# A change to a kernel

A Trainium2 kernel in raw Bass. Each change is traced through the code before it is run; then its result is given, and at the end why.

## The inputs

From the reference program:

~~~python
kernel_name = 'mk_macaron_d1_jaxref_r8_9af496'
~~~

The reference program's inputs, by name, type and shape:

~~~text
L0_attn_x: float32 [16, 256, 128]
L0_attn_W_in: float32 [256, 128]
L0_attn_conv_w: float32 [128, 1, 5]
L0_attn_conv_b: float32 [128]
L0_attn_a_param: float32 [128]
L0_attn_W_out: float32 [128, 128]
L0_attn_ln_w: float32 [128]
L0_attn_ln_b: float32 [128]
L0_ffn_router_weight: float32 [32, 128]
L0_ffn_router_bias: float32 [32]
L0_ffn_gate_w: float32 [32, 64, 128]
L0_ffn_up_w: float32 [32, 64, 128]
L0_ffn_down_w: float32 [32, 128, 64]
L0_ffn_shared_gate_w: float32 [128, 128]
L0_ffn_shared_up_w: float32 [128, 128]
L0_ffn_shared_down_w: float32 [128, 128]
~~~

## The kernel

This version passes the check below. Parts that the changes do not touch are left out, as marked.

~~~python
from contextlib import ExitStack
import concourse.bass as bass
from concourse import mybir
F32 = mybir.dt.float32
F32R = mybir.dt.float32r
I32 = mybir.dt.int32
ALU = mybir.AluOpType
ACT = mybir.ActivationFunctionType
AX = mybir.AxisListType
P = 128
SEQS, SEQ = 16, 256
BLK = 512
NBLK = SEQS * SEQ // BLK
TT = BLK // P
SB = BLK // SEQ
E, I = 32, 64
NPAIR = E * I // P
NT = NPAIR + 1
NG, PG = 4, E // 4
GTOP, TOP = 2, 4
SCALE = 2.5
K = 5
PADK = K // 2
EPS = 1e-5
FAR, GONE = -2.0e38, -3.0e38
LAG = 3
ORDER = [(1, 0), (1, 1), (1, 2)] + [f for b in range(NBLK - 3) for f in ((4, b), (1, b + 3))]
ORDER += [(4, NBLK - 3), (4, NBLK - 2), (4, NBLK - 1)]
RING = 3
BANKS = 2
NBATCH = 14
def pair_tile(q):
    return 4 + 12 * (q // 4) + q % 4
SHARED = 52
def gate_tile(j):
    return pair_tile(j - 1) if j else SHARED
def up_tile(j):
    return gate_tile(j) + (4 if j else 1)
def down_tile(j):
    return gate_tile(j) + (8 if j else 2)
CHUNKS = ((0, 2), (2, 6), (6, 11), (11, 16))
def chunk_of(q):
    return next(c for c, (lo, hi) in enumerate(CHUNKS) if lo <= q < hi)
WIN_G, WIN_V, WOUT, WROUTER = 0, 1, 2, 3
class Steps:
    def __init__(self, engine, sem, base):
        self.engine, self.sem, self.base, self.n = engine, sem, base, 0
    def done(self, instruction):
        instruction.then_inc(self.sem, 1)
        self.n += 1
    def wait(self):
        self.engine.wait_ge(self.sem, self.base + self.n)
def macaron_kernel(nc, x, W_in, conv_w, conv_b, a_param, W_out, ln_w, ln_b, router_w, router_b,
# ... lines 54 to 56 left out
    with ExitStack() as ctx:
        def sb(name, shape, dt=F32):
            return ctx.enter_context(nc.sbuf_tensor(name, shape, dt))
        def psum(name):
            return ctx.enter_context(nc.psum_tensor(name, [P, BLK], F32))
        def sem(name):
            return ctx.enter_context(nc.semaphore(name))
# ... lines 64 to 67 left out
        mixed = psum("mixed")
        routed = psum("routed")
        side_td = side[:, :].rearrange("p (t d) -> p t d", t=TT)
        side_te = side_td[:, :, 0:E]
        raw = sb("raw", [P, NPAIR * 4, P])
        wb = raw[:, :, :].rearrange("p (q c) d -> p q (c d)", q=NPAIR)
        wT_hbm = nc.dram_tensor("wT_hbm", [E, BLK], F32, kind="Internal").ap()
# ... lines 75 to 80 left out
        hold = sb("hold", [P, 7])
        beat_at = sb("beat_at", [P, NG, NG])
        bias_b = sb("bias_b", [P, E])
        lnw_b = sb("lnw_b", [P, P])
# ... lines 85 to 94 left out
        weighted = [sb("weighted0", [P, BLK]), sb("weighted1", [P, BLK])]
        hid = [sb(f"hid{n}", [P, BLK]) for n in range(RING)]
        hid_hi = [sb(f"hid_hi{n}", [P, BLK], F32R) for n in range(RING)]
        hid_lo = [sb(f"hid_lo{n}", [P, BLK], F32R) for n in range(RING)]
        LN = (1, 2, 3, 4)
        stats = {k: sb(f"stats{k}", [P, TT, 6]) for k in LN}
        meanvar = {k: sb(f"meanvar{k}", [P, TT, 2]) for k in LN}
        var_eps = {k: sb(f"var_eps{k}", [P, TT]) for k in LN}
        neg_mean = {k: sb(f"neg_mean{k}", [P, TT]) for k in LN}
# ... lines 104 to 109 left out
        def spare(k, b):
            return k == 1 and b == 1 or k == 4 and b % 2 == 1
        def hi_of(k, b):
            return spare_xT[0][:, :] if spare(k, b) else xT_hi[k][:, :]
        def lo_of(k, b):
            return spare_xT[1][:, :] if spare(k, b) else xT_lo[k][:, :]
        x_ln = sb("x_ln", [P, TT, P])
        x_res = sb("x_res", [P, TT, P])
        x1 = sb("x1", [P, TT, P])
        x1_b = sb("x1_b", [P, TT, P])
        x2 = [sb(f"x2_{n}", [P, TT, P]) for n in range(3)]
        x3 = sb("x3", [P, TT, P])
        ffn_sb = {k: sb(f"ffn_sb{k}", [P, BLK]) for k in (1, 4)}
        ffn_half = sb("ffn_half", [P, TT, P])
        gate_t = sb("gate_t", [P, BLK])
        val_pad = sb("val_pad", [P, SB, SEQ + 2 * PADK])
        conv = mixed[:, :].rearrange("p (s t) -> p s t", s=SB)
        y = sb("y", [P, BLK])
        y_hi = sb("y_hi", [P, BLK], F32R)
        y_lo = sb("y_lo", [P, BLK], F32R)
        res = sb("res", [P, TT, P])
        scaled = sb("scaled", [P, TT, P])
        tiny = sb("tiny", [P, TT, E])
        logit = sb("logit", [P, TT, E])
        logit_silu = sb("logit_silu", [P, TT, E])
        logit_inv = routed[:, 256:384].rearrange("p (t e) -> p t e", t=TT)
        score = routed[:, 0:128].rearrange("p (t e) -> p t e", t=TT)
        biased = routed[:, 128:256].rearrange("p (t e) -> p t e", t=TT)
        best1 = sb("best1", [P, TT * NG])
        is_best = sb("is_best", [P, TT, E])
        others = sb("others", [P, TT, E])
        n_best = sb("n_best", [P, TT * NG])
        far_single = sb("far_single", [P, TT * NG])
        best1_tied = sb("best1_tied", [P, TT * NG])
        best_other = sb("best_other", [P, TT * NG])
        best2 = sb("best2", [P, TT * NG])
        gsum = sb("gsum", [P, TT, NG])
        gdiff = sb("gdiff", [P, TT, NG * NG])
        beats = sb("beats", [P, TT * NG, NG])
        grank = sb("grank", [P, TT * NG])
        gmask = sb("gmask", [P, TT * NG], I32)
        masked = sb("masked", [P, TT, E + TOP])
        top8 = sb("top8", [P, TT, 8])
        replaced = sb("replaced", [P, TT, E + TOP])
        chosen = sb("chosen", [P, TT, E + 1])
        wsum = sb("wsum", [P, TT])
        winv = routed[:, 384:384 + TT]
        w_tok = sb("w_tok", [P, E, TT])
        wT = {k: sb(f"wT{k}", [P, P]) for k in (1, 4)}
        raw_loaded = [sem(f"raw_loaded{n}") for n in range(NBATCH)]
        vec_loaded = sem("vec_loaded")
        pool_const = sem("pool_const")
        dve_const = sem("dve_const")
        a_done = sem("a_done")
        w_transposed = sem("w_transposed")
        w_hi_done = sem("w_hi_done")
        w_lo_done = sem("w_lo_done")
        wT_stored = sem("wT_stored")
        wb_loaded = [sem(f"wb_loaded{c}") for c in range(len(CHUNKS))]
        gate_ready = sem("gate_ready")
        up_ready = sem("up_ready")
        silu_done = sem("silu_done")
        weighted_done = sem("weighted_done")
        hid_done = sem("hid_done")
# ... lines 174 to 186 left out
        logit_silu_done = {k: sem(f"logit_silu_done{k}") for k in (1, 4)}
        route = {k: sem(f"route{k}") for k in (1, 4)}
        route_transposed = {k: sem(f"route_transposed{k}") for k in (1, 4)}
        wT_done = {k: sem(f"wT_done{k}") for k in (1, 4)}
        x_ln_loaded = sem("x_ln_loaded")
        x_res_loaded = sem("x_res_loaded")
        mix_gate_ready = sem("mix_gate_ready")
        mix_gate_done = sem("mix_gate_done")
        mix_val_ready = sem("mix_val_ready")
        mix_val_done = sem("mix_val_done")
        mix = sem("mix")
        first_tap_done = sem("first_tap_done")
        halved_done = sem("halved_done")
        y_hi_done = sem("y_hi_done")
        y_lo_done = sem("y_lo_done")
        mix_out_ready = sem("mix_out_ready")
        res_done = sem("res_done")
        x1_b_done = sem("x1_b_done")
        scaled_done = sem("scaled_done")
        x2_done = sem("x2_done")
        x3_free = sem("x3_free")
        def at(table, b):
            return [(name, slot, b) for name, slot in table.items()]
        FIRST = {"norm 1": 0, "normalise 1": 0, "transpose 1": 2, "xT high 1": 2, "xT low 1": 2.5, "router 1": 3,
                 "logits 1": 3.5, "silu logits 1": 4, "route 1": (4.5, 5, 5.5, 6, 6.5, 7, 7.5, 8, 9, 9.5, 10),
                 "weights 1": 12}
        NEXT = {"stats 1": 11.5, "meanvar 1": 12, "norm 1": 13, "normalise 1": 14}
        PREPARE = {"transpose 1": 1, "xT high 1": 1, "xT low 1": 1.5, "router 1": 2, "logits 1": 2.5,
                   "silu logits 1": 3, "route 1": (4, 4.5, 5.5, 6, 6.5, 7, 8, 8.5, 9, 9.5, 10), "weights 1": 12}
        CHAIN = {"copy ffn 1": 2, "transpose ffn 1": 3, "add ffn 1": 3.5, "stats 2": 4, "meanvar 2": 4,
                 "norm 2": 4, "normalise 2": 5, "add ln_b": 9, "transpose 2": 7, "xT high 2": 7,
                 "xT low 2": 7.5, "mixer gate": 9, "tanh gate": 9, "mixer value": 10, "copy value": 10,
                 "conv": (11, 11.5, 12, 12.5, 13, 13.5), "y high": 14, "y low": 14,
                 "mixer out": 16, "mixer sum": 16.5}
        NORM4 = {"stats 3": 0, "meanvar 3": 0.5, "norm 3": 1, "normalise 3": 2, "scale 3": 3, "x2": 4.5, "stats 4": 5,
                 "meanvar 4": 5, "norm 4": 6, "normalise 4": 7, "transpose 4": 14, "xT high 4": 14, "xT low 4": 14.5}
        ROUTE4 = {"router 4": 1, "logits 4": 1.5, "silu logits 4": 2,
                  "route 4": (2.5, 3.5, 5.5, 6, 6.5, 7, 8, 8.5, 9, 9.5, 10.5), "weights 4": 12}
        OUTPUT = {"copy ffn 4": 2, "transpose ffn 4": 3, "halve ffn": 3, "add ffn 4": 6}
        PREPARE2 = {"stats 1": 0.5, "meanvar 1": 0.5, "norm 1": 1, "normalise 1": 2, "transpose 1": 4, "xT high 1": 4,
                    "xT low 1": 4.5, "router 1": 5, "logits 1": 5.5, "silu logits 1": 6,
                    "route 1": (6.5, 7, 7.5, 8, 8.5, 9, 9.5, 10, 10.5, 11, 11.5), "weights 1": 13}
        NORM4_0 = {**NORM4, "transpose 4": 8, "xT high 4": 8, "xT low 4": 8.5, "scale 3": 2, "x2": 3, "stats 4": 3.5,
                   "meanvar 4": 3.5, "norm 4": 4, "normalise 4": 5}
        ROUTE4_0 = {"router 4": 9, "logits 4": 9.5, "silu logits 4": 10,
                    "route 4": (10.5, 11, 11.5, 12, 12.5, 13, 13.5, 14, 14.5, 15, 15.5), "weights 4": 16}
        CHAIN1 = {**CHAIN, "transpose 2": 10, "xT high 2": 10, "xT low 2": 10.5, "mixer gate": 12, "tanh gate": 12,
                  "mixer value": 13, "copy value": 13, "conv": (16, 16, 16.5, 16.5, 16.5, 16.5)}
        REST1 = {}
        for step in ("y high", "y low", "mixer out", "mixer sum"):
            del CHAIN1[step]
        REST1 = {"y high": 1, "y low": 1, "mixer out": 4, "mixer sum": 4.5, "stats 3": 10.5}
        NORM4_1 = {"meanvar 3": 10.5, "norm 3": 11, "normalise 3": 12, "scale 3": 13, "x2": 14.5,
                   "stats 4": 15, "meanvar 4": 15, "norm 4": 16, "normalise 4": 16}
        XT4_1 = {"transpose 4": 1, "xT high 4": 1, "xT low 4": 1.5}
        ROUTE4_1 = {"router 4": 2, "logits 4": 2.5, "silu logits 4": 3,
                    "route 4": (3.5, 4, 5.5, 6, 6.5, 7, 8, 8.5, 9, 9.5, 10.5), "weights 4": 12}
        NORM4_7 = {"stats 3": 0, "meanvar 3": 0, "norm 3": 0, "normalise 3": 1, "scale 3": 1, "x2": 2, "stats 4": 2.5,
                   "meanvar 4": 2.5, "norm 4": 3, "normalise 4": 4, "transpose 4": 6, "xT high 4": 6, "xT low 4": 6.5}
        ROUTE4_7 = {"router 4": 7, "logits 4": 7.5, "silu logits 4": 8,
                    "route 4": (8.5, 9, 9.5, 10, 10.5, 11, 11, 11.5, 12, 12.5, 12.5), "weights 4": 14}
        def steps_beside(k, b):
            if (k, b) == (1, 0):
                return at(FIRST, 1)
            if (k, b) == (1, 1):
                return at(CHAIN, 0) + at(PREPARE2, 2)
            if (k, b) == (1, 2):
                return at(NORM4_0, 0) + at(ROUTE4_0, 0) + at(CHAIN1, 1) + at(NEXT, 3)
            if (k, b) == (4, 0):
                return at(REST1, 1) + at(NORM4_1, 1) + at({**CHAIN, "add ln_b": 16}, 2) + at(PREPARE, 3)
            if (k, b) == (1, 3):
                return at(XT4_1, 1) + at(ROUTE4_1, 1) + at(NORM4, 2) + at(OUTPUT, 0) + at(NEXT, 4)
            if (k, b) == (4, NBLK - 3):
                return at(CHAIN, NBLK - 1) + at(ROUTE4, NBLK - 2)
            if (k, b) == (4, NBLK - 2):
                return at(NORM4_7, NBLK - 1) + at(ROUTE4_7, NBLK - 1) + at(OUTPUT, NBLK - 3)
            if (k, b) == (4, NBLK - 1):
                return at(OUTPUT, NBLK - 2)
            if k == 1:
                return (at(NORM4, b - 1) + at(ROUTE4, b - 2) + at(OUTPUT, b - 3)
                        + (at(NEXT, b + 1) if b < NBLK - 1 else []))
            return at(CHAIN, b + 2) + at(PREPARE, b + 3)
        def due(steps, name, slot):
            return [b for step, when, b in steps if step == name and when == slot]
        def parts_due(steps, name, slot):
            return [(part, b) for step, when, b in steps if step == name
                    for part, part_slot in enumerate(when) if part_slot == slot]
        PARTS = 11
        ROUTE = 26
        LOGITS_READ = 2
        MIX = K + 1
        block = ctx.enter_context(nc.Block())
        setup_banks = [gate_ps[0], gate_ps[1], up_ps[0], up_ps[1]]
        def setup_bank(n):
            return setup_banks[n % len(setup_banks)][:, :]
        def first_tile(k, b):
            return ORDER.index((k, b)) * NT
        def first_pair(k, b):
            return ORDER.index((k, b)) * NPAIR
        @block.sync
        def _(sp):
            def load_x_ln(b):
                if b > 0:
                    sp.wait_ge(ln_normed[1], b)
                sp.dma_start(x_ln[:, :, :], x_blk[b]).then_inc(x_ln_loaded, 16)
            def load_x_res(b):
                if b > 0:
                    sp.wait_ge(ffn_added[1], b)
                sp.dma_start(x_res[:, :, :], x_blk[b]).then_inc(x_res_loaded, 16)
            def broadcast_weights(k, b):
                u = ORDER.index((k, b))
                sp.wait_ge(wT_done[k], b + 1)
                if u == 0:
                    sp.wait_ge(w_transposed, NBATCH)
                else:
                    for loaded in wb_loaded:
                        sp.wait_ge(loaded, u * 32)
# ... lines 304 to 312 left out
            def store(b):
                sp.wait_ge(ffn_added[4], b + 1)
                sp.dma_start(out_blk[b], x3[:, :, :]).then_inc(x3_free, 16)
# ... lines 316 to 324 left out
            for q in range(4):
# ... lines 326 to 331 left out
                if q == 0:
                    sp.dma_start(bias_b[:, :], router_b.partition_broadcast(P)).then_inc(vec_loaded, 16)
                    sp.dma_start(lnw_b[:, :], ln_w.partition_broadcast(P)).then_inc(vec_loaded, 16)
                    sp.dma_start(lnb_b[:, :], ln_b.partition_broadcast(P)).then_inc(vec_loaded, 16)
                    sp.dma_start(taps[:, :], conv_w.rearrange("d o k -> d (o k)")).then_inc(vec_loaded, 16)
                    sp.dma_start(cbias[:, :], conv_b.unsqueeze(1)).then_inc(vec_loaded, 16)
# ... lines 338 to 342 left out
            for u, (k, m) in enumerate(ORDER):
# ... lines 344 to 350 left out
                elif k == 1:
                    store(m - 3)
                elif m < NBLK - 4:
                    load_x_ln(m + 4)
                    load_x_res(m + 3)
                elif m == NBLK - 4:
                    load_x_res(NBLK - 1)
                elif m > NBLK - 3:
                    store(m - 1)
                if u + 1 < len(ORDER):
                    broadcast_weights(*ORDER[u + 1])
            store(NBLK - 1)
            sp.wait_ge(x3_free, 16 + 16 * NBLK)
        @block.gpsimd
        def _(pool):
            def hidden_low(k, b, j):
                n = first_tile(k, b) + j
                s = n % RING
                pool.wait_ge(hid_hi_done, n + 1)
                for half in range(2):
                    cols = slice(half * SEQ, half * SEQ + SEQ)
                    last = nc.gpsimd.tensor_tensor(hid_lo[s][:, cols], hid[s][:, cols],
                                                   hid_hi[s][:, cols].bitcast(F32), ALU.subtract)
                last.then_inc(hid_lo_done, 1)
            def norm_scale(k, b):
                st = Steps(pool, ln_scale[k], b * 4)
                pool.wait_ge(ln_stats[k], b * 2 + 2)
                st.done(nc.gpsimd.tensor_tensor(neg_mean[k][:, :], zeros[:, 0:TT], meanvar[k][:, :, 0],
                                                ALU.subtract))
                st.done(nc.gpsimd.tensor_tensor(var_eps[k][:, :], meanvar[k][:, :, 1], eps[:, :], ALU.add))
                st.wait()
                st.done(nc.gpsimd.tensor_tensor(rstd[k][:, :], var_eps[k][:, :], neg_half[:, :], ALU.pow))
                st.wait()
                st.done(nc.gpsimd.tensor_tensor(shift[k][:, :], neg_mean[k][:, :], rstd[k][:, :], ALU.mult))
            def output_add(b):
                pool.wait_ge(halved_done, b + 1)
                pool.wait_ge(x3_free, 16 + b * 16)
                nc.gpsimd.tensor_tensor(x3[:, :, :], ffn_half[:, :, :], x2[b % 3][:, :, :], ALU.add)\
                  .then_inc(ffn_added[4], 1)
            def unit(k, m):
                steps = steps_beside(k, m)
                for j in range(NT):
# ... lines 393 to 405 left out
                    for b in due(steps, "add ln_b", j):
                        bc = lnb_b[:, :].unsqueeze(1).broadcast_to([P, TT, P])
                        if b > 0:
                            pool.wait_ge(x2_done, b)
                        nc.gpsimd.tensor_tensor(x1_b[:, :, :], x1[:, :, :], bc, ALU.add).then_inc(x1_b_done, 1)
                    for b in due(steps, "y low", j):
                        pool.wait_ge(y_hi_done, b + 1)
# ... lines 413 to 428 left out
            const.done(nc.gpsimd.affine_select(
                out=beat_at[:, :, :], in_=zeros[:, 0:NG * NG].rearrange("p (g h) -> p g h", g=NG),
                fill=1e-37, compare_op=ALU.is_gt, base=0, pattern=[[1, NG], [-1, NG]], channel_multiplier=0))
            assert const.n == 5
            pool.wait_ge(vec_loaded, 16 * 6)
            for k, m in ORDER:
                unit(k, m)
            output_add(NBLK - 1)
        @block.scalar
        def _(act):
            def weight_high(n):
                act.wait_ge(w_transposed, n + 1)
                nc.scalar.activation(wt_hi[:, 4 * n:4 * n + 4, :].rearrange("p n c -> p (n c)"),
                                     setup_bank(n), ACT.Copy).then_inc(w_hi_done, 1)
            def silu_tile(k, b, j):
                n = first_tile(k, b) + j
                act.wait_ge(gate_ready, n + 1)
                if j == 0 and n > 0:
                    act.wait_ge(hid_done, n - NT + 1)
                bank = gate_ps[n % BANKS]
                nc.scalar.activation(bank[:, :] if j else silu_sb[:, :], bank[:, :], ACT.Silu).then_inc(silu_done, 1)
            def hidden_high(k, b, j):
                n = first_tile(k, b) + j
                s = n % RING
                act.wait_ge(hid_done, n + 1)
                if n >= RING:
                    act.wait_ge(down_done, n - RING + 1)
                nc.scalar.activation(hid_hi[s][:, :], hid[s][:, :], ACT.Copy).then_inc(hid_hi_done, 1)
            def ffn_copy(k, b):
                act.wait_ge(down_done, first_tile(k, b) + NT)
                nc.scalar.activation(ffn_sb[k][:, :], down_ps[:, :], ACT.Copy).then_inc(ffn_copied[k], 1)
            def halve_ffn(b):
                act.wait_ge(ffn_transposed[4], b + 1)
                if b > 0:
                    act.wait_ge(ffn_added[4], b)
                nc.scalar.activation(ffn_half[:, :, :], side_td, ACT.Copy, scale=0.5).then_inc(halved_done, 1)
            def xT_high(k, b):
                act.wait_ge(xn_transposed[k], b + 1)
                nc.scalar.activation(hi_of(k, b), side[:, :], ACT.Copy).then_inc(xT_hi_done[k], 1)
            def silu_logits(k, b):
                act.wait_ge(route[k], b * ROUTE + 2)
                nc.scalar.activation(logit_silu[:, :, :], logit[:, :, :], ACT.Silu)\
                  .then_inc(logit_silu_done[k], 1)
            def wT_copy(k, b):
                act.wait_ge(route_transposed[k], b + 1)
                u = ORDER.index((k, b))
                if u > 0:
                    act.wait_ge(wT_stored, u * 16)
                nc.scalar.activation(wT[k][:, :], side[:, 0:P], ACT.Copy).then_inc(wT_done[k], 1)
            def normalise(k, b, src):
                act.wait_ge(ln_scale[k], b * 4 + 4)
                if k == 2 and b > 0:
                    act.wait_ge(res_done, b)
                for t in range(TT):
                    last = nc.scalar.activation(normed[k][:, t, :], src[:, t, :], ACT.Identity,
                                                bias=shift[k][:, t:t + 1], scale=rstd[k][:, t:t + 1])
                last.then_inc(ln_normed[k], 1)
            def unit(k, m, before):
                steps = steps_beside(k, m)
                for j in range(NT):
                    silu_tile(k, m, j)
                    if j == 0:
                        if before is not None:
                            hidden_high(*before, NT - 1)
                    else:
                        hidden_high(k, m, j - 1)
                    for b in due(steps, "normalise 3", j):
                        normalise(3, b, res)
                    for b in due(steps, "copy ffn 4", j):
                        ffn_copy(4, b)
                    for b in due(steps, "halve ffn", j):
                        halve_ffn(b)
                    for b in due(steps, "normalise 1", j):
                        normalise(1, b, x_ln)
                    for b in due(steps, "xT high 1", j):
                        xT_high(1, b)
                    for b in due(steps, "copy ffn 1", j):
                        ffn_copy(1, b)
                    for b in due(steps, "silu logits 1", j):
                        silu_logits(1, b)
                    for b in due(steps, "normalise 4", j):
                        normalise(4, b, x2[b % 3])
                    for b in due(steps, "normalise 2", j):
                        normalise(2, b, x1)
                    for b in due(steps, "xT high 4", j):
                        xT_high(4, b)
                    for b in due(steps, "xT high 2", j):
                        xT_high(2, b)
                    for b in due(steps, "silu logits 4", j):
                        silu_logits(4, b)
                    for b in due(steps, "tanh gate", j):
                        act.wait_ge(mix_gate_ready, b + 1)
                        nc.scalar.activation(gate_t[:, :], side[:, :], ACT.Tanh, scale=0.5)\
                          .then_inc(mix_gate_done, 1)
                    for b in due(steps, "copy value", j):
                        act.wait_ge(mix_val_ready, b + 1)
                        nc.scalar.activation(val_pad[:, :, PADK:PADK + SEQ],
                                             side[:, :].rearrange("p (s t) -> p s t", s=SB), ACT.Copy)\
                          .then_inc(mix_val_done, 1)
                        act.wait_ge(mix_val_done, b + 1)
                        if b > 0:
                            act.wait_ge(mix, b * MIX)
                        nc.scalar.activation(conv, val_pad[:, :, 0:SEQ], ACT.Identity,
                                             bias=cbias_half[:, 0:1], scale=taps_half[:, 0:1])\
                          .then_inc(first_tap_done, 1)
                    for b in due(steps, "y high", j):
                        act.wait_ge(mix, b * MIX + MIX)
                        nc.scalar.activation(y_hi[:, :], y[:, :], ACT.Copy).then_inc(y_hi_done, 1)
                    for b in due(steps, "weights 1", j):
                        wT_copy(1, b)
                    for b in due(steps, "weights 4", j):
                        wT_copy(4, b)
            act.wait_ge(pool_const, 1)
            nc.scalar.activation(silu_sb[:, 0:1], zeros[:, 0:1], ACT.Silu)
            for n in range(NBATCH):
                weight_high(n)
                if n == 0:
                    normalise(1, 0, x_ln)
                if n == 1:
                    xT_high(1, 0)
                    act.wait_ge(ln_normed[1], 1)
                    act.dma_start(x_ln[:, :, :], x_blk[1]).then_inc(x_ln_loaded, 16)
                if n == 3:
                    silu_logits(1, 0)
                if n == 6:
                    act.wait_ge(vec_loaded, 16 * 6)
                    nc.scalar.activation(a_tanh[:, :], a_raw[:, :], ACT.Tanh).then_inc(a_done, 1)
            wT_copy(1, 0)
            for u, (k, m) in enumerate(ORDER):
                unit(k, m, ORDER[u - 1] if u else None)
            hidden_high(4, NBLK - 1, NT - 1)
            ffn_copy(4, NBLK - 1)
            halve_ffn(NBLK - 1)
        @block.vector
        def _(dve):
            V = nc.vector
            def weight_low(n):
                dve.wait_ge(w_hi_done, n + 1)
                V.tensor_tensor(wt_lo[:, 4 * n:4 * n + 4, :].rearrange("p n c -> p (n c)"), setup_bank(n),
                                wt_hi[:, 4 * n:4 * n + 4, :].rearrange("p n c -> p (n c)").bitcast(F32),
                                ALU.subtract).then_inc(w_lo_done, 1)
            def weigh_tile(k, b, j):
                n = first_tile(k, b) + j
                dve.wait_ge(silu_done, n + 1)
                dve.wait_ge(wb_loaded[chunk_of(j - 1)], n // NT * 32 + 32)
                V.tensor_tensor(weighted[j % 2][:, :], gate_ps[n % BANKS][:, :], wb[:, j - 1, :], ALU.mult)\
                 .then_inc(weighted_done, 1)
            def hidden_tile(k, b, j):
                n = first_tile(k, b) + j
                dve.wait_ge(up_ready, n + 1)
                if j:
                    dve.wait_ge(weighted_done, first_pair(k, b) + j)
                else:
                    dve.wait_ge(silu_done, n + 1)
                if n >= RING:
                    dve.wait_ge(hid_lo_done, n - RING + 1)
                factor = weighted[j % 2] if j else silu_sb
                V.tensor_tensor(hid[n % RING][:, :], factor[:, :], up_ps[n % BANKS][:, :], ALU.mult)\
                 .then_inc(hid_done, 1)
            def norm_stats(k, src):
                for t in range(TT):
                    last = V.bn_stats(stats[k][:, t, :], src[:, t, :])
                last.then_inc(ln_stats[k], 1)
            def norm_meanvar(k, b):
                dve.wait_ge(ln_stats[k], b * 2 + 1)
                V.memset(hold[:, k:k + 1], 0.0)
                for t in range(TT):
                    last = V.bn_aggr(meanvar[k][:, t, :], stats[k][:, t, :])
                last.then_inc(ln_stats[k], 1)
            def xT_low(k, b):
                dve.wait_ge(xT_hi_done[k], b + 1)
                V.tensor_tensor(lo_of(k, b), side[:, :], hi_of(k, b).bitcast(F32), ALU.subtract)\
                 .then_inc(xT_lo_done[k], 1)
            def route_logits(k, b, st):
                dve.wait_ge(logits_ready[k], b + 1)
                st.done(V.tensor_scalar(tiny[:, :, :], side_te, -1e-9, 1e-8, ALU.is_ge, ALU.mult))
                st.wait()
                st.done(V.tensor_tensor(logit[:, :, :], tiny[:, :, :], side_te, ALU.add))
                st.wait()
                st.done(V.reciprocal(logit_inv[:, :, :], logit[:, :, :]))
                st.wait()
            def route_part(k, b, st, part):
                if part == 0:
# ... lines 612 to 615 left out
                    st.done(V.tensor_tensor(biased[:, :, :], score[:, :, :],
                                            bias_b[:, :].unsqueeze(1).broadcast_to([P, TT, E]), ALU.add))
                g8 = lambda t: t[:, :, :].rearrange("p t (g c) -> p t g c", g=NG)
                if part == 1:
                    st.wait()
# ... lines 621 to 623 left out
                    st.done(V.tensor_tensor(g8(is_best), g8(biased),
                                            best1[:, :].rearrange("p (t g) -> p t g", t=TT).unsqueeze(3)
                                            .broadcast_to([P, TT, NG, PG]), ALU.is_equal))
                if part == 2:
                    st.wait()
# ... lines 629 to 694 left out
            def conv_tap(i, st, t):
                src = val_pad[:, :, t:t + SEQ]
                if t == 1:
                    dve.wait_ge(first_tap_done, i + 1)
                else:
                    st.wait()
                st.done(V.scalar_tensor_tensor(conv, src, taps_half[:, t:t + 1], conv, ALU.mult, ALU.add))
            def gate_value(i, st):
                dve.wait_ge(mix_gate_done, i + 1)
                st.wait()
                st.done(V.scalar_tensor_tensor(conv, gate_t[:, :].rearrange("p (s t) -> p s t", s=SB), 1.0, conv,
                                               ALU.add, ALU.mult))
            def recur(i, st):
                st.wait()
                if i > 0:
                    dve.wait_ge(y_lo_done, i)
                st.done(V.tensor_tensor_scan(y[:, :], decay[:, :], mixed[:, :], 0.0, ALU.mult, ALU.add))
                assert st.n == MIX
            def beside(slot, steps, routing, mixing):
# ... lines 714 to 718 left out
                for b in due(steps, "mixer sum", slot):
                    dve.wait_ge(mix_out_ready, b + 1)
                    V.tensor_tensor(res[:, :, :], side_td, normed[2][:, :, :], ALU.add).then_inc(res_done, 1)
                for b in due(steps, "stats 3", slot):
                    dve.wait_ge(res_done, b + 1)
# ... lines 724 to 816 left out
        def _(pe):
            def product(dst, w, moving_hi, moving_lo, w_lo, start, stop):
                nc.tensor.matmul(dst, w, moving_hi, start=start, stop=False)
                nc.tensor.matmul(dst, w, moving_lo, start=False, stop=False)
                return nc.tensor.matmul(dst, w_lo, moving_hi, start=False, stop=stop)
            def weights(n):
                pe.wait_ge(raw_loaded[n], {0: 48, NBATCH - 1: 48}.get(n, 16))
                if n >= len(setup_banks):
                    pe.wait_ge(w_lo_done, n - len(setup_banks) + 1)
                for t in range(4):
                    if 4 * n + t <= down_tile(0):
                        last = nc.tensor.transpose(setup_bank(n)[:, t * P:(t + 1) * P], raw[:, 4 * n + t, :],
                                                   ident[:, :])
                    else:
                        last = nc.tensor.transpose(setup_bank(n)[:, t * P:(t + 1) * P], raw[:, WROUTER, :],
                                                   ident[:, :])
                last.then_inc(w_transposed, 1)
            def bank_free(n):
                before = n - BANKS
                if before >= 0 and before % NT == 0:
                    pe.wait_ge(silu_done, before + 1)
                elif before >= 0:
                    pe.wait_ge(weighted_done, before // NT * NPAIR + before % NT)
            def up_tiles(k, b, j):
                n = first_tile(k, b) + j
                s = n % BANKS
                g, u = gate_tile(j), up_tile(j)
                bank_free(n)
                product(gate_ps[s][:, :], wt_hi[:, g, :], hi_of(k, b), lo_of(k, b), wt_lo[:, g, :],
                        True, True).then_inc(gate_ready, 1)
                if n >= BANKS:
                    pe.wait_ge(hid_done, n - BANKS + 1)
                product(up_ps[s][:, :], wt_hi[:, u, :], hi_of(k, b), lo_of(k, b), wt_lo[:, u, :],
                        True, True).then_inc(up_ready, 1)
            def down(k, b, j):
                n = first_tile(k, b) + j
                s = n % RING
                w = down_tile(j)
                if j == 0 and n > 0:
                    before = ORDER[n // NT - 1]
                    pe.wait_ge(ffn_copied[before[0]], before[1] + 1)
                pe.wait_ge(hid_hi_done, n + 1)
                nc.tensor.matmul(down_ps[:, :], wt_hi[:, w, :], hid_hi[s][:, :], start=(j == 0), stop=False)
                nc.tensor.matmul(down_ps[:, :], wt_lo[:, w, :], hid_hi[s][:, :], start=False, stop=False)
                pe.wait_ge(hid_lo_done, n + 1)
                nc.tensor.matmul(down_ps[:, :], wt_hi[:, w, :], hid_lo[s][:, :], start=False,
                                 stop=(j == NT - 1)).then_inc(down_done, 1)
            def transpose4(src, done):
                for t in range(TT):
                    last = nc.tensor.transpose(side[:, t * P:(t + 1) * P], src(t), ident[:, :])
                last.then_inc(done, 1)
            def transpose_norm(k, b):
                pe.wait_ge(ln_normed[k], b + 1)
                transpose4(lambda t: normed[k][:, t, :], xn_transposed[k])
            def transpose_ffn(k, b):
                pe.wait_ge(ffn_copied[k], b + 1)
                transpose4(lambda t: ffn_sb[k][:, t * P:(t + 1) * P], ffn_transposed[k])
            def router(k, b):
                pe.wait_ge(xT_lo_done[k], b + 1)
                w_hi, w_lo = wt_hi[:, WROUTER, 0:E], wt_lo[:, WROUTER, 0:E]
                for t in range(TT):
                    rows = slice(t * P, (t + 1) * P)
                    x_hi, x_lo = hi_of(k, b)[:, rows], lo_of(k, b)[:, rows]
                    nc.tensor.matmul(side_te[:, t, :], x_hi, w_hi, start=True, stop=False)
                    nc.tensor.matmul(side_te[:, t, :], x_hi, w_lo, start=False, stop=False)
                    last = nc.tensor.matmul(side_te[:, t, :], x_lo, w_hi, start=False, stop=True)
                last.then_inc(logits_ready[k], 1)
            def transpose_route(k, b):
                pe.wait_ge(route[k], b * ROUTE + ROUTE)
                nc.tensor.transpose(side[:, 0:P], w_tok[:, :, :].rearrange("p e t -> p (e t)"), ident[:, :])\
                  .then_inc(route_transposed[k], 1)
            def mixer_out(b):
                for t in range(TT):
                    rows = slice(t * P, (t + 1) * P)
                    nc.tensor.matmul(side[:, rows], y_hi[:, rows], wt_hi[:, WOUT, :], start=True, stop=False)
                    nc.tensor.matmul(side[:, rows], y_hi[:, rows], wt_lo[:, WOUT, :], start=False, stop=False)
                    last = nc.tensor.matmul(side[:, rows], y_lo[:, rows], wt_hi[:, WOUT, :],
                                            start=False, stop=True)
                last.then_inc(mix_out_ready, 1)
            def unit(k, m, before, side_read):
                steps = steps_beside(k, m)
                pe.wait_ge(xT_lo_done[k], m + 1)
                for j in range(NT):
                    up_tiles(k, m, j)
                    if j < LAG and before is not None:
                        down(*before, NT - LAG + j)
                    if j >= LAG:
                        down(k, m, j - LAG)
                    for b in due(steps, "transpose ffn 4", j):
                        pe.wait_ge(*side_read)
                        transpose_ffn(4, b)
                        side_read = (halved_done, b + 1)
                    for b in due(steps, "transpose 1", j):
                        pe.wait_ge(*side_read)
                        transpose_norm(1, b)
                        side_read = (xT_lo_done[1], b + 1)
                    for b in due(steps, "transpose ffn 1", j):
                        pe.wait_ge(*side_read)
                        transpose_ffn(1, b)
                        side_read = (ffn_added[1], b + 1)
                    for b in due(steps, "router 1", j):
                        pe.wait_ge(*side_read)
                        router(1, b)
                        side_read = (route[1], b * ROUTE + LOGITS_READ)
                    for b in due(steps, "router 4", j):
                        pe.wait_ge(*side_read)
                        router(4, b)
                        side_read = (route[4], b * ROUTE + LOGITS_READ)
                    for b in due(steps, "transpose 4", j):
                        pe.wait_ge(*side_read)
                        transpose_norm(4, b)
                        side_read = (xT_lo_done[4], b + 1)
                    for b in due(steps, "transpose 2", j):
                        pe.wait_ge(*side_read)
                        transpose_norm(2, b)
                        side_read = (xT_lo_done[2], b + 1)
                    for b in due(steps, "mixer gate", j):
                        pe.wait_ge(*side_read)
                        pe.wait_ge(xT_lo_done[2], b + 1)
                        product(side[:, :], wt_hi[:, WIN_G, :], xT_hi[2][:, :], xT_lo[2][:, :], wt_lo[:, WIN_G, :],
                                True, True).then_inc(mix_gate_ready, 1)
                        side_read = (mix_gate_done, b + 1)
                    for b in due(steps, "mixer value", j):
                        pe.wait_ge(*side_read)
                        product(side[:, :], wt_hi[:, WIN_V, :], xT_hi[2][:, :], xT_lo[2][:, :], wt_lo[:, WIN_V, :],
                                True, True).then_inc(mix_val_ready, 1)
                        side_read = (mix_val_done, b + 1)
                    for b in due(steps, "mixer out", j):
                        pe.wait_ge(*side_read)
                        pe.wait_ge(y_lo_done, b + 1)
                        mixer_out(b)
                        side_read = (res_done, b + 1)
                    for b in due(steps, "weights 1", j):
                        pe.wait_ge(*side_read)
                        transpose_route(1, b)
                        side_read = (wT_done[1], b + 1)
                    for b in due(steps, "weights 4", j):
                        pe.wait_ge(*side_read)
                        transpose_route(4, b)
                        side_read = (wT_done[4], b + 1)
                return side_read
            pe.wait_ge(pool_const, 4)
            weights(0)
            weights(1)
            transpose_norm(1, 0)
            weights(2)
            pe.wait_ge(w_lo_done, 1)
            router(1, 0)
            weights(3)
            for n in range(4, NBATCH):
                weights(n)
            pe.wait_ge(w_lo_done, NBATCH)
            transpose_route(1, 0)
            side_read = (wT_done[1], 1)
            for u, (k, m) in enumerate(ORDER):
                side_read = unit(k, m, ORDER[u - 1] if u else None, side_read)
            for j in range(NT - LAG, NT):
                down(4, NBLK - 1, j)
            pe.wait_ge(*side_read)
            transpose_ffn(4, NBLK - 1)
_INS = ["L0_attn_x", "L0_attn_W_in", "L0_attn_conv_w", "L0_attn_conv_b", "L0_attn_a_param", "L0_attn_W_out",
        "L0_attn_ln_w", "L0_attn_ln_b", "L0_ffn_router_weight", "L0_ffn_router_bias", "L0_ffn_gate_w",
        "L0_ffn_up_w", "L0_ffn_down_w", "L0_ffn_shared_gate_w", "L0_ffn_shared_up_w", "L0_ffn_shared_down_w"]
def kernel(**inputs):
# ... lines 981 to 985 left out
    for name in _INS:
        a = np.ascontiguousarray(inputs[name])
        arrays[f"in_{name}"] = a
        args.append(nc.dram_tensor(f"in_{name}", a.shape, mybir.dt.from_np(a.dtype), kind="ExternalInput").ap())
    shape = arrays["in_L0_attn_x"].shape
    out = nc.dram_tensor("out_x", shape, F32, kind="ExternalOutput").ap()
    macaron_kernel(nc, *args, out)
    r = run_bass_kernel_spmd(nc, [arrays], core_ids=[0])
    return r.results[0]["out_x"]
~~~

## The check

Each version is built for the chip and then run in the instruction-level simulator with its race detector on. The run must end, and the outputs must be finite and agree with the reference within bounds. A version can fail by a data race, a semaphore race, a deadlock, NaN or inf, wrong values, a read of memory that it has not written, or a refusal by the build. The simulator fills memory that was never written with NaN and refuses most reads of bytes that still belong to an earlier tile. The race detector takes semaphore waits and drains, with what follows from them, as order. Queue order serves between TensorE's matmuls and transposes, except in the row-tile case below; on another engine it does not order a compute instruction's write after an earlier compute instruction's read, whatever the distance. It also counts as data races, when nothing orders them, two engines on one PSUM bank and 32-partition quadrant, reads included; two matmuls from different row tiles of one tiling mode into one bank and quadrant; and two Pool instructions in which different Q7 cores both read or both write the same 16 partitions, the cores being counted from each operand's start partition. A wait on an engine's compute instruction covers its earlier compute instructions. Most reads of SBUF or PSUM bytes last written under another tensor's name are refused, padding included.

## Change 1, to the kernel above

~~~diff
--- before.py
+++ after.py
@@ -26,7 +26,7 @@
 LAG = 3
 ORDER = [(1, 0), (1, 1), (1, 2)] + [f for b in range(NBLK - 3) for f in ((4, b), (1, b + 3))]
 ORDER += [(4, NBLK - 3), (4, NBLK - 2), (4, NBLK - 1)]
-RING = 3
+RING = 4
 BANKS = 2
 NBATCH = 14
 def pair_tile(q):
@@ -138,15 +138,15 @@
         best1 = sb("best1", [P, TT * NG])
         is_best = sb("is_best", [P, TT, E])
         others = sb("others", [P, TT, E])
-        n_best = sb("n_best", [P, TT * NG])
-        far_single = sb("far_single", [P, TT * NG])
+        n_best = routed[:, 388:388 + TT * NG]
+        far_single = routed[:, 404:404 + TT * NG]
         best1_tied = sb("best1_tied", [P, TT * NG])
-        best_other = sb("best_other", [P, TT * NG])
-        best2 = sb("best2", [P, TT * NG])
+        best_other = routed[:, 420:420 + TT * NG]
+        best2 = routed[:, 436:436 + TT * NG]
         gsum = sb("gsum", [P, TT, NG])
         gdiff = sb("gdiff", [P, TT, NG * NG])
         beats = sb("beats", [P, TT * NG, NG])
-        grank = sb("grank", [P, TT * NG])
+        grank = routed[:, 452:452 + TT * NG]
         gmask = sb("gmask", [P, TT * NG], I32)
         masked = sb("masked", [P, TT, E + TOP])
         top8 = sb("top8", [P, TT, 8])
@@ -210,37 +210,38 @@
         FIRST = {"norm 1": 0, "normalise 1": 0, "transpose 1": 2, "xT high 1": 2, "xT low 1": 2.5, "router 1": 3,
                  "logits 1": 3.5, "silu logits 1": 4, "route 1": (4.5, 5, 5.5, 6, 6.5, 7, 7.5, 8, 9, 9.5, 10),
                  "weights 1": 12}
-        NEXT = {"stats 1": 11.5, "meanvar 1": 12, "norm 1": 13, "normalise 1": 14}
+        NEXT = {"stats 1": 14, "meanvar 1": 14.5, "norm 1": 15, "normalise 1": 16}
         PREPARE = {"transpose 1": 1, "xT high 1": 1, "xT low 1": 1.5, "router 1": 2, "logits 1": 2.5,
-                   "silu logits 1": 3, "route 1": (4, 4.5, 5.5, 6, 6.5, 7, 8, 8.5, 9, 9.5, 10), "weights 1": 12}
-        CHAIN = {"copy ffn 1": 2, "transpose ffn 1": 3, "add ffn 1": 3.5, "stats 2": 4, "meanvar 2": 4,
-                 "norm 2": 4, "normalise 2": 5, "add ln_b": 9, "transpose 2": 7, "xT high 2": 7,
-                 "xT low 2": 7.5, "mixer gate": 9, "tanh gate": 9, "mixer value": 10, "copy value": 10,
-                 "conv": (11, 11.5, 12, 12.5, 13, 13.5), "y high": 14, "y low": 14,
-                 "mixer out": 16, "mixer sum": 16.5}
-        NORM4 = {"stats 3": 0, "meanvar 3": 0.5, "norm 3": 1, "normalise 3": 2, "scale 3": 3, "x2": 4.5, "stats 4": 5,
-                 "meanvar 4": 5, "norm 4": 6, "normalise 4": 7, "transpose 4": 14, "xT high 4": 14, "xT low 4": 14.5}
-        ROUTE4 = {"router 4": 1, "logits 4": 1.5, "silu logits 4": 2,
-                  "route 4": (2.5, 3.5, 5.5, 6, 6.5, 7, 8, 8.5, 9, 9.5, 10.5), "weights 4": 12}
+                   "silu logits 1": 3, "route 1": (4.5, 5, 5.5, 6.5, 7, 8, 8.5, 9.5, 10.5, 11, 12), "weights 1": 13}
+        PROJECT = {"copy ffn 1": 2, "transpose ffn 1": 3, "add ffn 1": 3.5, "stats 2": 4, "meanvar 2": 4,
+                   "norm 2": 4, "normalise 2": 5, "transpose 2": 7, "xT high 2": 7, "xT low 2": 7.5,
+                   "mixer gate": 9, "tanh gate": 9, "mixer value": 10, "copy value": 10, "add ln_b": 15}
+        MIXER = {"conv": (0, 0.5, 1, 2, 3, 3.5), "y high": 5, "y low": 5, "mixer out": 7, "mixer sum": 7.5,
+                 "stats 3": 13}
+        NORM4 = {"meanvar 3": 0, "norm 3": 0, "normalise 3": 1, "scale 3": 2, "x2": 12.5, "stats 4": 13,
+                 "meanvar 4": 13.5, "norm 4": 14, "normalise 4": 15}
+        XT4 = {"transpose 4": 1, "xT high 4": 1, "xT low 4": 1.5}
+        ROUTE4 = {"router 4": 2, "logits 4": 2.5, "silu logits 4": 3,
+                  "route 4": (4.5, 5, 5.5, 6.5, 7, 8, 8.5, 9.5, 10.5, 11, 12), "weights 4": 13}
         OUTPUT = {"copy ffn 4": 2, "transpose ffn 4": 3, "halve ffn": 3, "add ffn 4": 6}
         PREPARE2 = {"stats 1": 0.5, "meanvar 1": 0.5, "norm 1": 1, "normalise 1": 2, "transpose 1": 4, "xT high 1": 4,
                     "xT low 1": 4.5, "router 1": 5, "logits 1": 5.5, "silu logits 1": 6,
                     "route 1": (6.5, 7, 7.5, 8, 8.5, 9, 9.5, 10, 10.5, 11, 11.5), "weights 1": 13}
-        NORM4_0 = {**NORM4, "transpose 4": 8, "xT high 4": 8, "xT low 4": 8.5, "scale 3": 2, "x2": 3, "stats 4": 3.5,
-                   "meanvar 4": 3.5, "norm 4": 4, "normalise 4": 5}
+        WHOLE = {**PROJECT, "add ln_b": 9, "conv": (11, 11.5, 12, 12.5, 13, 13.5), "y high": 14, "y low": 14,
+                 "mixer out": 16, "mixer sum": 16.5}
+        NORM4_0 = {"stats 3": 0, "meanvar 3": 0.5, "norm 3": 1, "normalise 3": 2, "scale 3": 2, "x2": 3, "stats 4": 3.5,
+                   "meanvar 4": 3.5, "norm 4": 4, "normalise 4": 5, "transpose 4": 8, "xT high 4": 8, "xT low 4": 8.5}
         ROUTE4_0 = {"router 4": 9, "logits 4": 9.5, "silu logits 4": 10,
                     "route 4": (10.5, 11, 11.5, 12, 12.5, 13, 13.5, 14, 14.5, 15, 15.5), "weights 4": 16}
-        CHAIN1 = {**CHAIN, "transpose 2": 10, "xT high 2": 10, "xT low 2": 10.5, "mixer gate": 12, "tanh gate": 12,
-                  "mixer value": 13, "copy value": 13, "conv": (16, 16, 16.5, 16.5, 16.5, 16.5)}
-        REST1 = {}
-        for step in ("y high", "y low", "mixer out", "mixer sum"):
-            del CHAIN1[step]
-        REST1 = {"y high": 1, "y low": 1, "mixer out": 4, "mixer sum": 4.5, "stats 3": 10.5}
+        PROJECT1 = {**PROJECT, "transpose 2": 10, "xT high 2": 10, "xT low 2": 10.5, "mixer gate": 12,
+                    "tanh gate": 12, "mixer value": 13, "copy value": 13}
+        MIXER1 = {**MIXER, "stats 3": 10.5}
         NORM4_1 = {"meanvar 3": 10.5, "norm 3": 11, "normalise 3": 12, "scale 3": 13, "x2": 14.5,
                    "stats 4": 15, "meanvar 4": 15, "norm 4": 16, "normalise 4": 16}
-        XT4_1 = {"transpose 4": 1, "xT high 4": 1, "xT low 4": 1.5}
-        ROUTE4_1 = {"router 4": 2, "logits 4": 2.5, "silu logits 4": 3,
-                    "route 4": (3.5, 4, 5.5, 6, 6.5, 7, 8, 8.5, 9, 9.5, 10.5), "weights 4": 12}
+        PROJECT2 = {**PROJECT1, "normalise 2": 9, "add ln_b": 16}
+        MIXER6 = {**MIXER, "stats 3": 8}
+        NORM4_6 = {"meanvar 3": 8.5, "norm 3": 9, "normalise 3": 10, "scale 3": 11, "x2": 12.5, "stats 4": 13,
+                   "meanvar 4": 13, "norm 4": 14, "normalise 4": 15}
         NORM4_7 = {"stats 3": 0, "meanvar 3": 0, "norm 3": 0, "normalise 3": 1, "scale 3": 1, "x2": 2, "stats 4": 2.5,
                    "meanvar 4": 2.5, "norm 4": 3, "normalise 4": 4, "transpose 4": 6, "xT high 4": 6, "xT low 4": 6.5}
         ROUTE4_7 = {"router 4": 7, "logits 4": 7.5, "silu logits 4": 8,
@@ -249,23 +250,24 @@
             if (k, b) == (1, 0):
                 return at(FIRST, 1)
             if (k, b) == (1, 1):
-                return at(CHAIN, 0) + at(PREPARE2, 2)
+                return at(WHOLE, 0) + at(PREPARE2, 2)
             if (k, b) == (1, 2):
-                return at(NORM4_0, 0) + at(ROUTE4_0, 0) + at(CHAIN1, 1) + at(NEXT, 3)
+                return at(NORM4_0, 0) + at(ROUTE4_0, 0) + at(PROJECT1, 1) + at(NEXT, 3)
             if (k, b) == (4, 0):
-                return at(REST1, 1) + at(NORM4_1, 1) + at({**CHAIN, "add ln_b": 16}, 2) + at(PREPARE, 3)
-            if (k, b) == (1, 3):
-                return at(XT4_1, 1) + at(ROUTE4_1, 1) + at(NORM4, 2) + at(OUTPUT, 0) + at(NEXT, 4)
+                return at(MIXER1, 1) + at(NORM4_1, 1) + at(PROJECT2, 2) + at(PREPARE, 3)
+            if (k, b) == (1, NBLK - 1):
+                return (at(MIXER6, b - 1) + at(NORM4_6, b - 1) + at(XT4, b - 2) + at(ROUTE4, b - 2)
+                        + at(OUTPUT, b - 3))
             if (k, b) == (4, NBLK - 3):
-                return at(CHAIN, NBLK - 1) + at(ROUTE4, NBLK - 2)
+                return at(XT4, b + 1) + at(ROUTE4, b + 1) + at(WHOLE, b + 2)
             if (k, b) == (4, NBLK - 2):
-                return at(NORM4_7, NBLK - 1) + at(ROUTE4_7, NBLK - 1) + at(OUTPUT, NBLK - 3)
+                return at(NORM4_7, b + 1) + at(ROUTE4_7, b + 1) + at(OUTPUT, b - 1)
             if (k, b) == (4, NBLK - 1):
-                return at(OUTPUT, NBLK - 2)
+                return at(OUTPUT, b - 1)
             if k == 1:
-                return (at(NORM4, b - 1) + at(ROUTE4, b - 2) + at(OUTPUT, b - 3)
-                        + (at(NEXT, b + 1) if b < NBLK - 1 else []))
-            return at(CHAIN, b + 2) + at(PREPARE, b + 3)
+                return (at(MIXER, b - 1) + at(XT4, b - 2) + at(ROUTE4, b - 2) + at(OUTPUT, b - 3)
+                        + at(NEXT, b + 1))
+            return at(NORM4, b + 1) + at(PROJECT, b + 2) + at(PREPARE, b + 3)
         def due(steps, name, slot):
             return [b for step, when, b in steps if step == name and when == slot]
         def parts_due(steps, name, slot):
@@ -518,6 +520,8 @@
                         silu_logits(4, b)
                     for b in due(steps, "tanh gate", j):
                         act.wait_ge(mix_gate_ready, b + 1)
+                        if b > 0:
+                            act.wait_ge(mix, b * MIX)
                         nc.scalar.activation(gate_t[:, :], side[:, :], ACT.Tanh, scale=0.5)\
                           .then_inc(mix_gate_done, 1)
                     for b in due(steps, "copy value", j):
@@ -900,7 +904,9 @@
                     up_tiles(k, m, j)
                     if j < LAG and before is not None:
                         down(*before, NT - LAG + j)
-                    if j >= LAG:
+                    if j == LAG + 1:
+                        down(k, m, 0)
+                    if j > LAG:
                         down(k, m, j - LAG)
                     for b in due(steps, "transpose ffn 4", j):
                         pe.wait_ge(*side_read)
~~~

### Trace

1. Diff, hunk by hunk.
 - `RING` 3→4: `hid`, `hid_hi`, `hid_lo` gain one slot each; the waits `n - RING + 1` shift.
 - `n_best`, `far_single`, `best_other`, `best2`, `grank` become [P, 16] slices of the PSUM bank `routed`.
 - Tables: `CHAIN` splits into `PROJECT` and `MIXER`; `NORM4` loses its transpose to `XT4`; slots of `NEXT`, `PREPARE`, `ROUTE4` and several edge units move.
 - `steps_beside`: blocks are distributed anew over the units.
 - ACT "tanh gate": new wait `mix >= b * MIX` before `gate_t` is written.
 - PE: `down(k, m, 0)` moves from j=3 to j=4.

2. Space. Three slots of 512 fp32 add 6 KiB per partition; 5 × 64 B leave. The large buffers are `raw` 32 KiB, rings now 24 KiB, about thirty-five 2 KiB tiles, and two weight arrays of about 28 KiB each, so with the small ones roughly 190 KiB against the usable 208 KiB or so. The omitted allocations prevent an exact sum, but the growth is small.

3. `routed` columns: score 0–127, biased 128–255, logit_inv 256–383, winv 384–387, then 388–403, 404–419, 420–435, 436–451, 452–467. They are disjoint and inside 512. All are fp32, so the 4-byte write rule holds. Does any VectorE instruction now take two PSUM tensors? The Trainium skill's PSUM page says the second would read as zeros. `best1`, `best1_tied`, `is_best`, `others`, `gsum`, `beats`, `gmask` remain in SBUF, which leaves one PSUM partner for `best1` with `far_single`, `best1_tied` with `best_other`, and `best1` with `best2`. The route_part lines are partly left out, so the exact pairings cannot be confirmed. On printed lines only `V` touches `routed`; ACT's silu reads SBUF `logit`. No cross-engine bank conflict shows.

4. Ring of 4. `hidden_tile(n)` waits `hid_lo_done >= n-3`, tile n-4's low part, which itself waited for the high part; both readers of `hid[s]` are finished. `hidden_high(n)` waits `down_done >= n-3`, so down of n-4 has read `hid_hi[s]` and `hid_lo[s]`. Pool's low part follows `hid_hi_done >= n+1`. The slot is reused safely.

5. Down order. j=0,1,2 issue the previous unit's tiles 14,15,16; j=3 none; j=4 tiles 0 and 1; j=16 tile 13. All 17 come once. Does the delay close a cycle? Before down(0), PE runs `up_tiles(4)`, needing `hid_done` and `weighted_done` of tile 2. Tile 2's hid slot needs low of previous tile 15, whose high part needed down of 11, already issued. `hidden_high(3)` needs previous down 16, at PE j=2. `hidden_high(4)` needs down(0), and ACT reaches it at j=5. Down(0)'s `ffn_copied` comes from ACT j=2. No cycle arises.

6. Coverage with NBLK=8. (1,1): all of block 0. (1,2): norm4/route4 of 0, PROJECT1 1, NEXT 3. (4,0): mixer and NORM4_1 of 1, PROJECT2 2, PREPARE 3. (1,3): MIXER 2, XT4/ROUTE4 1, OUTPUT 0, NEXT 4. (4,1): NORM4 2, PROJECT 3, PREPARE 4. Middle (1,5): MIXER 4, XT4/ROUTE4 3, OUTPUT 2, NEXT 6. (4,4): NORM4 5, PROJECT 6, PREPARE 7. (1,7): MIXER6/NORM4_6 6, ROUTE4 5, OUTPUT 4. (4,5): ROUTE4 6, WHOLE 7. (4,6): block 7, OUTPUT 5. (4,7): OUTPUT 6. Each step occurs once per block and precedes its user.

7. Could `gate_t`, `val_pad` or `mixed` be overwritten while block b-1's convolution runs? In (4,0), tanh of block 2 at slot 12 waits `mix >= 12`; DVE finishes block 1 at slot 3.5. `copy value` follows tanh on ACT, at slot 13, so `val_pad` is covered by that same wait; the first tap into `mixed` has its own. `conv_tap` with t=1 waits `first_tap_done >= i+1`. DVE's taps may run one unit later without harm.

8. `normed[2]` now lives until the next unit's mixer sum. `normalise(2, b)` waits `res_done >= b`: in (4,0) it is at slot 9, after sum 1 at 7.5; in (4,1) block 2's sum was in (1,3). That wait also puts ACT after PE's reads of `y_hi` for b-1, before `y high` of b. `recur` waits `y_lo_done >= i` for `y`.

9. `x1_b`. "add ln_b" for b waits `x2_done >= b`. (4,1): b=3 at slot 15, x2 of 2 at 12.5. (4,0): slot 16 after 14.5. (4,5): slot 9, x2 of 6 done in (1,7). The `x2` ring: x2(3) in (4,2) replaces x2(0); output_add(0) ran on Pool in (1,3), before add ln_b(3), so the `x1_b_done` dependency orders it, provided the left-out x2 line waits on it. x2(6) in (1,7) replaces x2(3), added in (1,6).

10. `res`, `normed[3]`, `shift[3]`: normalise 3 of b-1 precedes `y high` of b on ACT, for instance (4,1) slot 1 against (1,4) slot 5; `y_hi_done`→`y_lo_done`→`mix_out_ready` carries that order to the next `res` write and statistics.

11. `xT[4]`: even blocks use `xT_hi[4]`, odd ones spare. (4,5) reads spare while XT4 6 writes `xT_hi[4]`, last read by (4,4); (4,6) is the converse. PE's transpose semaphore covers earlier reads.

12. The `side` chain. (1,4): transpose 4 at 1, router 2, ffn 3, mixer out 7, weights 13. (4,1): 1, 2, 3, 7, 9, 10, 13. (4,0) at 13: mixer value, then weights, with ACT's copy value textually before `wT_copy`. Route ends at DVE slot 12, before PE 13. Each reader stands at or before the next writer's slot, so no loop of waits forms.

13. SP. (4,0) loads x_ln(4) after `ln_normed[1] >= 4`, reached at (1,2) slot 16, then x_res(3) after the add in (4,0) at 3.5; the broadcast then waits for slot 13. store(0) in (1,3) needs the add at slot 6, before the `wT_done` of slot 13. Each wait has an earlier source. beside, broadcast_weights, unit (Pool) and kernel are partly left out and are not guessed at.

14. Weighing. No printed line leads to a failure. The riskiest new access is the block-crossing reuse of `gate_t` and `val_pad`, closed by `act.wait_ge(mix, b * MIX)` before tanh. The remaining doubt is a two-PSUM-input pairing in the hidden routing lines. The forecast is that the version passes.

Verdict before the run: it passes the check (chance of passing: 83 in 100).

### Result

The version passed the check. It also gave the right result on a Trainium2 chip.

## Why change 1 passed

A near version deadlocked:

~~~text
DeadlockException: Deadlock detected!
simulate(): machine quiescent with 31 timeline(s) still parked — deadlock:
  core 0 I-163: parked on SemWait { wait: SyncWait { sync_type: semaphore, id: 169, ant_name: Some("wT_done1"), wait_mode: sem_ge_imm, wait_value: Some(4), wait_reg: None }, receive_overhead_ns: 0 }
  core 0 I-1961: parked on SemWait { wait: SyncWait { sync_type: semaphore, id: 183, ant_name: Some("res_done"), wait_mode: sem_ge_imm, wait_value: Some(2), wait_reg: None }, receive_overhead_ns: 8 }
[cut]
~~~

From that version to this one:

~~~diff
--- before.py
+++ after.py
@@ -239,5 +239,5 @@
         NORM4_1 = {"meanvar 3": 10.5, "norm 3": 11, "normalise 3": 12, "scale 3": 13, "x2": 14.5,
                    "stats 4": 15, "meanvar 4": 15, "norm 4": 16, "normalise 4": 16}
-        PROJECT2 = {**PROJECT, "add ln_b": 16}
+        PROJECT2 = {**PROJECT1, "normalise 2": 9, "add ln_b": 16}
         MIXER6 = {**MIXER, "stats 3": 8}
         NORM4_6 = {"meanvar 3": 8.5, "norm 3": 9, "normalise 3": 10, "scale 3": 11, "x2": 12.5, "stats 4": 13,
~~~

The easiest place to break is unit (4, 0), which holds MIXER1 of block 1 and PROJECT2 of block 2. `normalise` waits `act.wait_ge(res_done, b)`, so block 2 needs `res_done` at 2, meaning block 1's "mixer sum". That sum (slot 7.5) follows "mixer out" (slot 7), which needs `y_lo_done`, which needs ACT's "y high" at slot 5.

The near version built PROJECT2 on PROJECT, putting "normalise 2" at slot 5. Within one slot ACT's code runs "normalise 2" before "y high", so ACT parks ahead of the instruction that must release it. That is a cycle. The message's `res_done` wait for 2 is likely this one; the `wT_done1` wait for 4 is likely SP's broadcast for (1, 3), held up behind it.

PE had a second cycle: "transpose 2" at 7 stands before "mixer out" at 7 in its code.

`PROJECT2 = {**PROJECT1, "normalise 2": 9, "add ln_b": 16}` moves "normalise 2" behind "y high", and PROJECT1 moves "transpose 2" to 10. Elsewhere the previous block's sum falls in an earlier unit: (1, 1) for block 1, (1, b+2) for the middle units, (1, 7) for block 7. The rule is in the code: each engine's waits hold its own later instructions.

The trace in hindsight. The forecast was right. Step 8 decided it: "in (4,0) it is at slot 9, after sum 1 at 7.5". It did not spell out that within one slot "y high" stands behind "normalise 2" on ACT, and step 14 named `gate_t` and `val_pad` as riskiest instead.

Step 6 is false in "(1,1): all of block 0": that unit holds only WHOLE of block 0, with PREPARE2 of block 2. Norm4 and route4 of block 0 are in (1, 2), its OUTPUT in (1, 3).

Steps 2, 3, 9 and 13 rested partly on left-out lines. The pass settles for this check that the space fits, that the values agree with the statistics in `routed`, and that the unseen `x2` order is enough. The chip run gave the right result too.

To carry over. When a slot table is reassigned so that one block's later phase shares a unit with the next block's earlier phase, compare each cross-block wait with the instruction that releases it, including the textual order of steps within one slot on each engine.
